# A change to a kernel

A Trainium2 kernel in raw Bass. Each change is traced through the code before it is run; then its result is given, and at the end why.

## The inputs

From the reference program:

~~~python
kernel_name = 'mk_adaln_ffn_d2_seqx_r4_790d44'
~~~

The reference program's inputs, by name, type and shape:

~~~text
x: float32 [4, 512, 512]
fside_BxSxS_0: float32 [4, 512, 512]
cond_512: float32 [4, 128]
L0_cond_w: float32 [512]
L0_cond_u: float32 [512]
L0_ffn_router_scale: float32 [512]
L0_ffn_gate_w: float32 [512, 8]
L0_ffn_gate_up: float32 [8, 512, 1024]
L0_ffn_down: float32 [8, 512, 512]
L0_ffn_per_expert_scale: float32 [8]
L1_cond_w: float32 [512]
L1_cond_u: float32 [512]
L1_ffn_Wg: float32 [512, 8]
L1_ffn_w1: float32 [8, 512, 2048]
L1_ffn_w2: float32 [8, 2048, 512]
~~~

## The kernel

This version passes the check below. Parts that the changes do not touch are left out, as marked.

~~~python
from contextlib import ExitStack
import numpy as np
import concourse.bass as bass
from concourse import mybir
F32 = mybir.dt.float32
F32R = mybir.dt.float32r
BF16 = mybir.dt.bfloat16
I32 = mybir.dt.int32
U32 = mybir.dt.uint32
ALU = mybir.AluOpType
ACT = mybir.ActivationFunctionType
AX = mybir.AxisListType
P = 128
B, T, D = 4, 512, 512
S = B * T
NT = S // P
KD = D // P
TB = T // P
E = 8
NQ = B * KD
# ... lines 21 to 26 left out
HROWS = S + P
# ... lines 28 to 32 left out
NTX = CAP // P
# ... lines 34 to 37 left out
NZ = 3
XRD = 2
E30 = float(np.exp(np.float64(30.0)))
CLIP = 30.0
assert NG * P == ROWS and 2 * S // P + E - 1 <= NG
ROUTE_A, ROUTE_B = NT // 2 + 2, NT // 2 + 5
ROUTE = ((0, 0, NT), (1, 0, NT // 2), (1, NT // 2, NT))
def static_wait(eng, sem, value):
# ... lines 46 to 52 stand in the diff
            return ctx.enter_context(nc.sbuf_tensor(name, shape, dt))
        def sem(name):
            return ctx.enter_context(nc.semaphore(name))
        hbuf = [nc.dram_tensor(f"hbuf{l}", (HROWS, D), F32, kind="Internal").ap() for l in range(2)]
# ... lines 57 to 59 left out
        ident = sb("ident", [P, P], F32)
# ... lines 61 to 83 left out
        gate = [par[:, 5 * KD + l * KD * E:5 * KD + (l + 1) * KD * E].rearrange("p (k e) -> p k e", k=KD)
                for l in range(2)]
        gate0s = sb("gate0s", [P, KD, E], F32)
        tsum = sb("tsum", [P, B], F32)
        tf = sb("tf", [P, B], F32)
        half = sb("half", [P, B], F32)
        gsc = sb("gsc", [P, B], F32)
        ew = sb("ew", [P, 2, KD], F32)
        dcy = sb("dcy", [P, 2, KD], F32)
        ssq = sb("ssq", [P, NT], F32)
        rms = sb("rms", [P, NT], F32)
        rstd = sb("rstd", [P, NT], F32)
        lgs = sb("lgs", [P, NT, E], F32)
# ... lines 97 to 113 left out
        first = sb("first", [P, 1], F32)
# ... lines 115 to 128 left out
        def at(kb, name, shape, dt):
            nbytes = int(np.prod(shape[1:])) * (2 if dt == BF16 else 4)
            off = int(kb * 1024)
# ... lines 132 to 149 stand in the diff
            return w[:, bass.ds(n, 1), :, :].rearrange("p o k f -> p (o k) f")
        wplace = cmp_m[:, :, :].rearrange("p e j -> p (e j)")[:, 0:NTAB].bitcast(I32)
        xr = [at(96 + 2 * i, f"xr{i}", [P, D], F32) for i in range(XRD)]
# ... lines 153 to 181 left out
        def w2c(w, p):
            return w[p][:, KD * HC:].rearrange("p (s d) -> p s d", s=2)
        bank = [ctx.enter_context(nc.psum_tensor(f"bank{i}", [P, 512], F32)) for i in range(8)]
# ... lines 185 to 190 stand in the diff
        GP, UP, TX, TA, YD, TRD = bank[0], bank[1], bank[2], bank[3], bank[4], bank[5]
        HB, TXF = [bank[5], bank[6]], bank[7]
        TXS = [bank[7], bank[6]]
# ... lines 194 to 200 stand in the diff
        s_hs = [sem(f"h_stored{i}") for i in range(2)]
        s_tab, s_more = sem("tile_tables"), sem("row_counts")
        s_oh, s_idxp, s_idx = sem("slot_one_hots"), sem("slot_tokens_summed"), sem("slot_tokens")
        s_wv, s_wtp, s_wt = sem("weight_terms"), sem("slot_weights_summed"), sem("slot_weights")
        s_const = sem("pool_constants")
# ... lines 206 to 222 stand in the diff
        s_ms, s_rms = sem("mean_square"), sem("rms")
        s_vr = sem("vector_routing_steps")
        s_ex = sem("router_exp")
# ... lines 226 to 239 left out
        c_ekv, c_nf, c_nb, c_df, c_db = (sem("D_" + n) for n in ("ekv", "nf", "nb", "df", "db"))
        c_dd, c_dv, c_s1, c_s2, c_den = (sem("D_" + n) for n in ("dd", "dv", "s1", "s2", "den"))
        c_num, c_rat, c_tr, c_rt, c_out = (sem("D_" + n) for n in ("num", "rat", "tr", "rt", "ratio_stored"))
# ... lines 243 to 253 left out
        end_c = [sem(f"routing_ended{l}") for l in range(2)]
        end_d = sem("layer0_ended")
        end_f = sem("layer1_ended")
        def stage_ended(eng, s, of=5):
            eng.drain().then_inc(s, 1)
            eng.wait_ge(s, of)
        block = ctx.enter_context(nc.Block())
        @block.sync
# ... lines 262 to 320 stand in the diff
                static_wait(sp, d_lgu, t - 1)
                sp.dma_start(rgu[p][:, :, :].rearrange("p k f -> p (k f)"),
                             gu[bass.ds(e, 1)].rearrange("o p f -> (o p) f"), cond=c,
                             bounds_check="skip_entire_dma").then_inc(d_rgu[p], 16)
            def load_dn(t, p):
                e = sp.value_load(eidi[0:1, bass.ds(t, 1)], min_val=0, max_val=E - 1)
                c = sp.value_load(chgi[0:1, bass.ds(t, 1)], min_val=0, max_val=1)
                static_wait(sp, d_ldn, t - 1)
# ... lines 329 to 393 left out
        def _(pl):
# ... lines 395 to 398 left out
            g.memset(ones[:, :], 1.0).then_inc(s_const, 1)
            g.memset(one8[:, :], 1.0).then_inc(s_const, 1)
            g.memset(tick[:, :], 0.0).then_inc(s_const, 1)
            g.iota(iota_i[:, :], [[1, P]], base=0, channel_multiplier=0).then_inc(s_const, 1)
            g.iota(part_i[:, :], [[0, 1]], base=0, channel_multiplier=1).then_inc(s_const, 1)
            pl.wait_ge(s_const, 7)
            g.affine_select(out=ident[:, :], in_=ident[:, :], compare_op=ALU.not_equal, fill=1.0, base=0,
                            pattern=[[-1, P]], channel_multiplier=1).then_inc(s_const, 1)
            g.affine_select(out=tri[:, :], in_=tri[:, :], compare_op=ALU.is_gt, fill=0.0, base=0,
                            pattern=[[1, P]], channel_multiplier=-1).then_inc(s_const, 1)
            g.tensor_copy(iota_t[:, :], iota_i[:, 0:NTAB]).then_inc(s_const, 1)
            g.tensor_copy(iota_c[:, :], iota_i[:, :]).then_inc(s_const, 1)
            g.tensor_copy(part[:, :], part_i[:, :]).then_inc(s_const, 1)
            pl.wait_ge(s_const, 12)
            g.tensor_copy(iota_e[:, :], iota_t[:, 0:E]).then_inc(s_const, 1)
            g.tensor_scalar(iota_m[:, :], iota_t[:, 0:NT], float(P), None, ALU.mult).then_inc(s_const, 1)
            g.tensor_scalar(padrow[:, :], part[:, :], float(S), None, ALU.add).then_inc(s_const, 1)
            for k in range(2):
                g.tensor_scalar(jrel[:, k * NT:(k + 1) * NT], iota_t[:, 0:NT], float(-NT), None, ALU.add)\
# ... lines 418 to 451 stand in the diff
                if t >= XRD:
                    pl.wait_ge(d_tx, t - XRD + 1)
                g.indirect_dma_start(xr[n][:, :], None, hbuf[0][:, :],
                                     bass.IndirectOffsetOnAxis(idx[0][:, t:t + 1], 0),
                                     bounds_check=HROWS - 1, oob_is_err=False).then_inc(d_xr[n], 16)
            def scatter_d(t):
                pl.wait_ge(d_ye, t + 1)
                if t >= 1:
                    pl.wait_ge(d_yo, 16 * t)
                g.indirect_dma_start(out[:, :], bass.IndirectOffsetOnAxis(idx[0][:, t:t + 1], 0), yb[t % 2][:, :], None,
                                     bounds_check=HROWS - 1, oob_is_err=True, compute_op=ALU.add).then_inc(d_yo, 16)
            for t in range(XRD + 1):
                gather_d(t)
            pl.wait_ge(s_xo, 16 * B)
            def lo_dn(t, p):
                c = pl.value_load(chgi[0:1, bass.ds(t, 1)], min_val=0, max_val=1)
                pl.wait_ge(d_hdn, t + 1)
                static_wait(pl, d_ldn, t)
# ... lines 470 to 483 left out
                    g.tensor_tensor(cD["e21"][:, :], cD["dd"][:, :], cD["kT"][:, :], ALU.mult).then_inc(c_dv, 1)
# ... lines 485 to 490 left out
                    g.tensor_tensor(cD["nf"][:, :], cD["nf"][:, :], cD["nb"][:, :], ALU.add).then_inc(c_s1, 1)
                    pl.wait_ge(c_db, i + 1)
                    g.tensor_tensor(cD["df"][:, :], cD["df"][:, :], cD["db"][:, :], ALU.add).then_inc(c_s2, 1)
                    pl.wait_ge(c_s2, i + 1)
                    g.tensor_tensor(cD["dd"][:, :], cD["df"][:, :], cD["dd"][:, :], ALU.add).then_inc(c_den, 1)
# ... lines 496 to 546 left out
                scatter_f(E - 1, j)
            pl.wait_ge(f_yo, 16 * NG)
            stage_ended(pl, end_f)
# ... lines 550 to 616 stand in the diff
                c = act.value_load(chgi[0:1, bass.ds(t, 1)], min_val=0, max_val=1)
                act.wait_ge(d_rgu[p], 16 * n_in)
                static_wait(act, d_gu, t - 1)
                static_wait(act, d_hgu, t)
# ... lines 621 to 624 left out
                s.activation(tick[0:1, 2:3], tick[0:1, 0:1], ACT.Copy).then_inc(d_hgu, 1)
            def hi_dn(t, p, n_in):
                c = act.value_load(chgi[0:1, bass.ds(t, 1)], min_val=0, max_val=1)
                act.wait_ge(d_rdn[p], 16 * n_in)
                static_wait(act, d_dn, t - 1)
                static_wait(act, d_hdn, t)
# ... lines 631 to 634 left out
                s.activation(tick[0:1, 4:5], tick[0:1, 0:1], ACT.Copy).then_inc(d_hdn, 1)
# ... lines 636 to 648 left out
            def stage_d(i, first, turn, nxt=True):
                for p in range(2):
# ... lines 651 to 660 left out
                    if p == 0 and turn:
                        act.wait_ge(c_tr, i - 1)
                        s.activation(rtb[:, :, :], quad(TRD), ACT.Copy).then_inc(c_rt, 1)
# ... lines 664 to 676 left out
            for j in range(NT):
                act.wait_ge(e_x[j % 8], 16 * (j // 8 + 1))
                if j >= 2:
# ... lines 680 to 689 stand in the diff
            hi_w(w1c, f_wh1, 0, 0, 1)
            stage_ended(act, end_c[1])
            softmax(2)
            hi_w(w2c, f_wh2, 0, 0, 1)
            def hi_xg(st, par_next, cols, txb):
                act.wait_ge(f_tx, st + 1)
                s.activation(XTh[:, par_next, :, cols], quad(txb), ACT.Copy).then_inc(f_xh, 1)
            def hi_h(f, p):
                act.wait_ge(f_h, f + 1)
                for h, (c, n) in enumerate(PART):
                    if h == 1:
                        static_wait(act, f_hl, 2 * f)
# ... lines 702 to 707 left out
            for G in range(NGRP):
# ... lines 709 to 726 left out
                if g == 3:
                    act.wait_ge(f_y, 4 * G + 4)
                    static_wait(act, f_yo, 16 * NTX * e)
                    for j in range(NTX):
                        s.activation(yo[j][:, :], bank[j][:, :], ACT.Copy,
                                     scale=wts[1][:, NTX * e + j:NTX * e + j + 1]).then_inc(f_ye, 1)
            stage_ended(act, end_f)
        @block.tensor
        def _(pe):
            m = nc.tensor
            def turn_rows(bank_, rows, np_=P, width=P):
# ... lines 738 to 766 stand in the diff
                m.matmul(RK[:, j0 * E:j1 * E], tri[:, :], msk[:, j0:j1, :].rearrange("p j e -> p (j e)"),
                         start=True, stop=False, skip_group_check=True)
                for j in range(j1 - 1):
# ... lines 770 to 777 left out
            def slot_tokens(n):
                l, j0, j1 = ROUTE[n]
                for k in range(2):
                    pe.wait_ge(s_oh, 2 * n + k + 1)
                    for j in range(j0, j1):
                        last = m.matmul(IDXB[l], ohlo[l][:, k, j, :],
                                        idxv[l][:, k, j, :, :].rearrange("p n g -> p (n g)"),
                                        start=(j0 == 0 and k == 0 and j == 0), stop=(j1 == NT and k == 1 and j == NT - 1),
                                        skip_group_check=True)
                if j1 == NT:
                    last.then_inc(s_idxp, 1)
            def slot_weights(n):
                l, j0, j1 = ROUTE[n]
                for k in range(2):
                    pe.wait_ge(s_wv, 2 * n + k + 1)
                    for j in range(j0, j1):
                        last = m.matmul(WTSB[l], ohlo[l][:, k, j, :],
                                        wtsv[l][:, k, j, :, :].rearrange("p n g -> p (n g)"),
                                        start=(j0 == 0 and k == 0 and j == 0), stop=(j1 == NT and k == 1 and j == NT - 1),
                                        skip_group_check=True)
# ... lines 798 to 838 left out
            def stage_d(i, first, turn, nxt=True):
# ... lines 840 to 847 left out
                if turn:
                    pe.wait_ge(c_rat, i - 1)
                    turn_rows(TRD, lambda j: cD["rat"][:, j * P:(j + 1) * P]).then_inc(c_tr, 1)
# ... lines 851 to 860 left out
            stage_d(NQ + 3, False, False, False)
            down(NG - 1, 1, *row_tile(NG - 1))
            stage_ended(pe, end_d)
# ... lines 864 to 872 stand in the diff
            slot_weights(1)
            stage_ended(pe, end_c[1])
            ranks(2)
            slot_tokens(2)
            slot_weights(2)
            def turn_xg(st, n, n_in, txb, before):
                pe.wait_ge(f_xg[n], 16 * n_in)
                static_wait(pe, f_xl, before)
                turn_rows(txb, lambda k: xg[n][:, k * P:(k + 1) * P]).then_inc(f_tx, 1)
            def hidden1(f, sub, wp, xp, four, five, not_four):
# ... lines 883 to 889 left out
                with pe.If(five):
                    static_wait(pe, f_hl, 2 * f)
# ... lines 892 to 897 left out
            def y_part(f, sub, wp, hp, zeroed, four, five, not_four):
# ... lines 899 to 901 left out
                def rows(j, c):
# ... lines 903 to 950 left out
                    stage_f(e, g, False, now, after)
                stage_f(e, 3, True, now, after)
            stage_ended(pe, end_f)
# ... lines 954 to 959 stand in the diff
            dve.wait_ge(s_aset, 1)
# ... lines 961 to 967 stand in the diff
                     .then_inc(s_vset, 1)
# ... lines 969 to 1040 stand in the diff
                ins.then_inc(s_vr, 1)
                dve.wait_ge(s_vr, steps[0])
            def over_e(a):
                return a.unsqueeze(2).to_broadcast([P, a.shape[1], E])
# ... lines 1045 to 1058 stand in the diff
                v.tensor_tensor(lgs[:, js, :], lgs[:, js, :], over_e(mx[:, js]), ALU.subtract).then_inc(s_lx, 1)
                dve.wait_ge(s_ex, n + 1)
                link(v.tensor_reduce(sm[:, js], ex[:, js, :], AX.X, ALU.add))
# ... lines 1062 to 1074 left out
                v.tensor_tensor(msk[:, js, :], oh[:, 0, js, :], oh[:, 1, js, :], ALU.add).then_inc(s_mk, 1)
            def place(n):
                l, j0, j1 = ROUTE[n]
# ... lines 1078 to 1131 left out
            def one_hots(n):
                l, j0, j1 = ROUTE[n]
# ... lines 1134 to 1157 left out
            def weight_parts(n):
                l, j0, j1 = ROUTE[n]
# ... lines 1160 to 1181 left out
            def weight_terms(n):
                l, j0, j1 = ROUTE[n]
# ... lines 1184 to 1189 left out
            def weights_of_slots(l):
                dve.wait_ge(s_wtp, l + 1)
                link(v.tensor_copy(wts[l][:, :], WTSB[l][:, 0:NG]))
                link(v.tensor_tensor(wts[l][:, :], wts[l][:, :], WTSB[l][:, NG:2 * NG], ALU.add))
                v.tensor_tensor(wts[l][:, :], wts[l][:, :], WTSB[l][:, 2 * NG:3 * NG], ALU.add).then_inc(s_wt, 1)
            stage_ended(dve, end_c[0])
# ... lines 1196 to 1201 stand in the diff
            def lo_gu(t, p, half):
                c = dve.value_load(chgi[0:1, bass.ds(t, 1)], min_val=0, max_val=1)
                ks = slice(half * KD // 2, (half + 1) * KD // 2)
                if half == 0:
                    dve.wait_ge(d_hgu, t + 1)
                static_wait(dve, d_lgu, t)
# ... lines 1208 to 1220 left out
                v.tensor_tensor(cD["df"][:, :], cD["ek"][:, :], cD["kT"][:, :], ALU.mult).then_inc(c_ekv, 1)
                static_wait(dve, c_dm, q)
                v.scalar_tensor_tensor(cD["dd"][:, :], cD["e21"][:, :], E30, cD["ek"][:, :],
                                       ALU.min, ALU.subtract).then_inc(c_dd, 1)
# ... lines 1225 to 1248 left out
                v.scalar_tensor_tensor(cD["rat"][:, :], cD["num"][:, :], -1.0, cD["inv"][:, :],
                                       ALU.mult, ALU.mult).then_inc(c_rat, 1)
# ... lines 1251 to 1324 left out
            for G in range(NGRP):
# ... lines 1326 to 1335 left out
                if g == 3 and e + 1 < E:
                    for j in range(NTX):
                        dve.wait_ge(f_ye, NTX * e + j + 1)
                        v.memset(bank[j][:, :], 0.0).then_inc(f_yz, 1)
            stage_ended(dve, end_f)
def kernel(x, fside_BxSxS_0, cond_512, L0_cond_w, L0_cond_u, L0_ffn_router_scale, L0_ffn_gate_w,
# ... lines 1342 to 1349 left out
    def blocks(a, k):
        a = np.asarray(a)
        return a.reshape(a.shape[0], k, P, a.shape[2]).transpose(0, 2, 1, 3).reshape(a.shape[0], P, -1)
    w1 = np.asarray(L1_ffn_w1).reshape(E, KD, P, NC1, HC).transpose(0, 3, 2, 1, 4).reshape(E * NC1, P, KD * HC)
# ... lines 1354 to 1359 stand in the diff
        "rowpar": np.concatenate([np.asarray(cond_512).reshape(-1), np.asarray(L0_ffn_per_expert_scale)]),
        "gu": blocks(L0_ffn_gate_up, KD),
        "dn": blocks(L0_ffn_down, KD),
# ... lines 1363 to 1372 left out
~~~

## The check

Each version is built for the chip and then run in the instruction-level simulator with its race detector on. The run must end, and the outputs must be finite and agree with the reference within bounds. A version can fail by a data race, a semaphore race, a deadlock, NaN or inf, wrong values, a read of memory that it has not written, or a refusal by the build. The simulator fills memory that was never written with NaN and refuses most reads of bytes that still belong to an earlier tile. The race detector takes semaphore waits and drains, with what follows from them, as order. Queue order serves between TensorE's matmuls and transposes, except in the row-tile case below; on another engine it does not order a compute instruction's write after an earlier compute instruction's read, whatever the distance. It also counts as data races, when nothing orders them, two engines on one PSUM bank and 32-partition quadrant, reads included; two matmuls from different row tiles of one tiling mode into one bank and quadrant; and two Pool instructions in which different Q7 cores both read or both write the same 16 partitions, the cores being counted from each operand's start partition. A wait on an engine's compute instruction covers its earlier compute instructions. Most reads of SBUF or PSUM bytes last written under another tensor's name are refused, padding included.

## Change 1, to the kernel above

~~~diff
--- before.py
+++ after.py
@@ -46,7 +46,7 @@
     if isinstance(value, int) and value <= 0:
         return
     eng.wait_ge(sem, value)
-def adaln_moe_kernel(nc, x, fs_t, params, rowpar, gu, dn, wc, out):
+def adaln_moe_kernel(nc, x, x_t, fs_t, params, rowpar, gu, dn, wc, out):
     ctx = ExitStack()
     with ctx:
         def sb(name, shape, dt):
@@ -132,18 +132,20 @@
             assert arena0 + off + nbytes <= nc.sbuf_usable_end, (name, off + nbytes, nc.sbuf_usable_end - arena0)
             return nc.alloc_sbuf_tensor_at(name, shape, dt, offset=arena0 + off)
         h_rows = at(0, "h_rows", [P, NT, D], F32)
-        x_rows = at(32, "x_rows", [P, NT, D], F32)
+        sgT = at(32, "sgT", [P, NQ, T], F32)
         zero = at(64, "zero", [P, D], F32)
         iota_i = at(66, "iota_i", [P, P], I32)
         cmp_t = at(68, "cmp_t", [P, NTAB, E], F32)
         a_at = 72
         cA = {}
-        for n, deep in (("kT", 2), ("e1", 2), ("e20", 2), ("e21", 2), ("ek", 2), ("ekv", 2), ("nb", 2), ("db", 2),
-                        ("dv", 2), ("rat", 2), ("nf", 4), ("df", 4), ("dd", 4), ("r0", 4)):
+        for n, deep in (("kT", 4), ("e1", 2), ("e20", 4), ("e21", 2), ("ek", 2), ("ekv", 2), ("e2k", 4), ("nf", 2),
+                        ("nb", 2), ("df", 2), ("db", 2), ("dm", 2), ("r0", 2), ("t", 2), ("hT", 4)):
             cA[n] = at(a_at, "A_" + n, [P, deep, T], F32)
             a_at += 2 * deep
-        hT = [at(a_at, "hT0", [P, 2, KD, P], F32), at(104, "hT1", [P, 2, KD, P], F32)]
-        sqj = at(a_at + 4, "sqj", [P, D], F32)
+        diag = at(a_at, "diag", [P, NQ, P], F32)
+        hT1 = at(104, "hT1", [P, 2, KD, P], F32)
+        sqj = at(a_at + 8, "sqj", [P, D], F32)
+        dec0 = at(a_at + 10, "dec0", [P, B, KD], F32)
         wgu = at(0, "wgu", [P, 4, KD, 2 * F0], F32R)
         wdn = at(64, "wdn", [P, 4, KD, D], F32R)
         def place_of(w, n):
@@ -185,6 +187,7 @@
         dec = bank[7][:, 0:2 * B * KD].rearrange("p (l b c) -> p l b c", l=2, b=B)
         TR = [bank[0], bank[1]]
         HTB = [bank[2], bank[3]]
+        NUM, DEN = [bank[2], bank[3]], [bank[5], bank[6]]
         LGS, RK, TOT = [bank[4], bank[4], bank[7]], bank[5], bank[6]
         IDXB = [bank[6][:, 128:128 + 2 * NG], bank[0][:, 0:2 * NG]]
         WTSB = [bank[6][:, 256:256 + 3 * NG], bank[1][:, 0:3 * NG]]
@@ -194,7 +197,7 @@
         def quad(bk):
             return bk[:, :].rearrange("p (k f) -> p k f", k=4)
         s_par = sem("params_in")
-        s_x = sem("x_in")
+        s_x = [sem(f"x_in{b}") for b in range(B)]
         s_zero = sem("zero_made")
         s_zout = sem("zero_filled")
         s_xo = sem("x_to_out")
@@ -206,17 +209,17 @@
         s_vset = sem("vector_setup_steps")
         s_aset = sem("scalar_setup_steps")
         s_sig = sem("sigmoid_x")
-        s_kin = [sem(f"k_in{i}") for i in range(2)]
+        s_kin = [sem(f"k_in{i}") for i in range(4)]
         s_e1, s_e20, s_e21 = sem("exp_k"), sem("exp_k_u0"), sem("exp_k_u1")
         s_eko = [sem(f"ek_stored{i}") for i in range(2)]
         s_euo = [sem(f"eu_stored{i}") for i in range(2)]
         s_ek, s_ekv = sem("ek_clipped"), sem("ekv_made")
         s_nf, s_nb, s_df, s_db = sem("num_forward"), sem("num_backward"), sem("den_forward"), sem("den_backward")
-        s_dd, s_dv = sem("bonus_den"), sem("bonus_num")
-        s_s1, s_s2, s_den = sem("num_sum"), sem("den_sum"), sem("den_made")
+        s_e2c, s_e2k = sem("bonus_clipped"), sem("bonus_num")
+        s_diag, s_dp, s_np = sem("decay_diagonal"), sem("den_summed"), sem("num_summed")
         s_dm, s_ln, s_r0, s_t, s_a = (sem(n) for n in ("den_bounded", "den_ln", "inverse", "den_inverse", "num_inverse"))
         c_dm, c_inv = sem("D_den_bounded"), sem("D_inverse")
-        s_num, s_rat, s_tr = sem("num_made"), sem("ratio_made"), sem("ratio_turned")
+        s_rat, s_hT, s_tr = sem("ratio_made"), sem("h_made"), sem("h_turned0")
         s_h = sem("h_part")
         s_ht, s_hte, s_lg = sem("h_turned"), sem("h_turned_copied"), sem("logits")
         s_sq = sem("h_squared")
@@ -262,59 +265,54 @@
         def _(sp):
             sp.dma_start(par[:, :], params).then_inc(s_par, 16)
             sp.dma_start(rowp[:, :], rowpar.partition_broadcast(P)).then_inc(s_par, 16)
-            def load_k(b, ct):
-                p, q = ct % 2, b * KD + ct
-                static_wait(sp, s_dv, q - 1)
-                static_wait(sp, s_e21, q - 1)
-                sp.dma_start(cA["kT"][:, p, :], fs_t[q]).then_inc(s_kin[p], 16)
-            def store_e(b, ct):
-                p, q = ct % 2, b * KD + ct
+            def load_k(q):
+                static_wait(sp, s_e2k, q - 3)
+                static_wait(sp, s_e21, q - 3)
+                sp.dma_start(cA["kT"][:, q % 4, :], fs_t[q]).then_inc(s_kin[q % 4], 16)
+            def store_e(q):
+                p = q % 2
                 sp.wait_ge(s_ek, q + 1)
                 sp.dma_start(ek_d[q], cA["ek"][:, p, :]).then_inc(s_eko[p], 16)
                 sp.wait_ge(s_e21, q + 1)
                 sp.dma_start(eu_d[q], cA["e21"][:, p, :]).then_inc(s_euo[p], 16)
             def load_x(b):
-                sp.dma_start(x_rows[:, b * TB:(b + 1) * TB, :], x[b * TB:(b + 1) * TB].rearrange("j p d -> p j d"))\
-                  .then_inc(s_x, 16)
-            load_k(0, 0)
-            load_k(0, 1)
-            load_x(0)
-            store_e(0, 0)
-            load_k(0, 2)
-            load_x(1)
-            store_e(0, 1)
-            load_k(0, 3)
-            load_x(2)
-            load_x(3)
-            sp.wait_ge(s_zero, 1)
-            for l in range(2):
-                sp.dma_start(hbuf[l][S:HROWS, :], zero[:, :]).then_inc(s_zout, 16)
-            sp.dma_start(out[S:HROWS, :], zero[:, :]).then_inc(s_zout, 16)
+                sp.dma_start(sgT[:, b * KD:(b + 1) * KD, :], x_t[b * KD:(b + 1) * KD].rearrange("q p t -> p q t"))\
+                  .then_inc(s_x[b], 16)
             def copy_x(b):
-                sp.dma_start(out[bass.ds(b * T, T), :], x[bass.ds(b * TB, TB)].rearrange("j p d -> (j p) d"))\
+                sp.dma_start(out[b * T:(b + 1) * T, :], x[b * TB:(b + 1) * TB].rearrange("j p d -> (j p) d"))\
                   .then_inc(s_xo, 16)
             def store_h(b):
                 sp.wait_ge(s_h, (b + 1) * KD)
-                sp.dma_start(hbuf[0][bass.ds(b * T, T), :].rearrange("(j p) d -> p j d", p=P),
-                             h_rows[:, bass.ds(b * TB, TB), :]).then_inc(s_hs[0], 16)
-            def stage_a(b):
-                for ct in range(KD):
-                    load_k(b, ct)
-                    store_e(b if ct >= 2 else b - 1, (ct + 2) % KD)
-                copy_x(b - 1)
-                store_h(b - 1)
-            with sp.Fori(1, B) as b:
-                stage_a(b)
-            store_e(B - 1, 2)
-            store_e(B - 1, 3)
-            copy_x(B - 1)
+                sp.dma_start(hbuf[0][b * T:(b + 1) * T, :].rearrange("(j p) d -> p j d", p=P),
+                             h_rows[:, b * TB:(b + 1) * TB, :]).then_inc(s_hs[0], 16)
+            load_k(0)
+            load_k(1)
+            load_x(0)
+            load_k(2)
+            load_x(1)
+            load_k(3)
+            for q in range(NQ):
+                b, ct = divmod(q, KD)
+                store_e(q)
+                if q + 4 < NQ:
+                    load_k(q + 4)
+                if q < 2:
+                    load_x(q + 2)
+                if q == 2:
+                    sp.wait_ge(s_zero, 1)
+                    for l in range(2):
+                        sp.dma_start(hbuf[l][S:HROWS, :], zero[:, :]).then_inc(s_zout, 16)
+                    sp.dma_start(out[S:HROWS, :], zero[:, :]).then_inc(s_zout, 16)
+                if ct == 3:
+                    copy_x(b)
+                    if b >= 1:
+                        store_h(b - 1)
             store_h(B - 1)
+            stage_ended(sp, end_c[0])
             for p in range(2):
                 sp.wait_ge(s_eko[p], 16 * NQ // 2)
                 sp.wait_ge(s_euo[p], 16 * NQ // 2)
-            sp.wait_ge(s_zout, 16 * NZ)
             sp.wait_ge(s_hs[0], 16 * B)
-            stage_ended(sp, end_c[0])
             def load_gu(t, p):
                 e = sp.value_load(eidi[0:1, bass.ds(t, 1)], min_val=0, max_val=E - 1)
                 c = sp.value_load(chgi[0:1, bass.ds(t, 1)], min_val=0, max_val=1)
@@ -418,34 +416,35 @@
                  .then_inc(s_const, 1)
             def carry_wait(c):
                 g.tensor_tensor(tick[0:1, c:c + 1], tick[0:1, 0:1], tick[0:1, 0:1], ALU.add)
-            def inverse_check(q, n):
+            def bonus(q):
+                p = q % 2
+                pl.wait_ge(s_e1, q + 1)
+                static_wait(pl, s_db, q - 1)
+                static_wait(pl, s_eko[p], 16 * (q // 2))
+                g.tensor_scalar(cA["ek"][:, p, :], cA["e1"][:, p, :], E30, None, ALU.min).then_inc(s_ek, 1)
+                static_wait(pl, s_nb, q - 1)
+                pl.wait_ge(s_ek, q + 1)
+                g.tensor_tensor(cA["ekv"][:, p, :], cA["ek"][:, p, :], cA["kT"][:, q % 4, :], ALU.mult)\
+                 .then_inc(s_ekv, 1)
+                pl.wait_ge(s_e20, q + 1)
+                g.tensor_scalar(cA["e20"][:, q % 4, :], cA["e20"][:, q % 4, :], E30, None, ALU.min).then_inc(s_e2c, 1)
+                static_wait(pl, s_np, q - 3)
+                pl.wait_ge(s_e2c, q + 1)
+                g.tensor_tensor(cA["e2k"][:, q % 4, :], cA["e20"][:, q % 4, :], cA["kT"][:, q % 4, :], ALU.mult)\
+                 .then_inc(s_e2k, 1)
+            def inverse_check(q):
                 pl.wait_ge(s_r0, q + 1)
-                g.tensor_tensor(cA["df"][:, n, :], cA["dd"][:, n, :], cA["r0"][:, n, :], ALU.mult).then_inc(s_t, 1)
-            def stage_a(b, first):
-                for ct in range(KD):
-                    p, q = ct % 2, b * KD + ct
-                    pl.wait_ge(s_dd, q + 1)
-                    static_wait(pl, s_num, q - 1)
-                    g.tensor_tensor(cA["dv"][:, p, :], cA["dd"][:, ct, :], cA["kT"][:, p, :], ALU.mult)\
-                     .then_inc(s_dv, 1)
-                    if not (first and ct < 2):
-                        inverse_check(q - 2, (ct + 2) % 4)
-                    pl.wait_ge(s_nb, q + 1)
-                    g.tensor_tensor(cA["nf"][:, ct, :], cA["nf"][:, ct, :], cA["nb"][:, p, :], ALU.add)\
-                     .then_inc(s_s1, 1)
-                    pl.wait_ge(s_db, q + 1)
-                    g.tensor_tensor(cA["df"][:, ct, :], cA["df"][:, ct, :], cA["db"][:, p, :], ALU.add)\
-                     .then_inc(s_s2, 1)
-                    pl.wait_ge(s_s2, q + 1)
-                    g.tensor_tensor(cA["dd"][:, ct, :], cA["df"][:, ct, :], cA["dd"][:, ct, :], ALU.add)\
-                     .then_inc(s_den, 1)
-            stage_a(0, True)
-            with pl.Fori(1, B) as b:
-                stage_a(b, False)
-            inverse_check(NQ - 2, 2)
-            inverse_check(NQ - 1, 3)
+                static_wait(pl, s_rat, q - 1)
+                g.tensor_tensor(cA["t"][:, q % 2, :], cA["dm"][:, q % 2, :], cA["r0"][:, q % 2, :], ALU.mult)\
+                 .then_inc(s_t, 1)
+            for q in range(NQ + 3):
+                if q >= 3:
+                    inverse_check(q - 3)
+                if q < NQ:
+                    bonus(q)
             stage_ended(pl, end_c[0])
             pl.wait_ge(s_tab, 5)
+            pl.wait_ge(s_zout, 16 * NZ)
             pl.wait_ge(s_idx, 1)
             def gather_d(t):
                 n = t % XRD
@@ -550,67 +549,82 @@
         @block.scalar
         def _(act):
             s = nc.scalar
-            act.wait_ge(s_vset, 1)
+            act.wait_ge(s_vset, 2)
             s.activation(tf[:, :], tsum[:, :], ACT.Sigmoid).then_inc(s_aset, 1)
             act.wait_ge(s_par, 32)
             for l in range(2):
                 s.activation(ew[:, l, :], w_col[l], ACT.Exp).then_inc(s_aset, 1)
             act.wait_ge(s_aset, 3)
             s.activation(dcy[:, :, :], ew[:, :, :], ACT.Exp, scale=-1.0).then_inc(s_aset, 1)
-            def route_tile(l, j, n):
-                p = n % 2
-                act.wait_ge(s_ht, NT * l + j + 1)
-                s.activation(hT[l][:, p, :, :], quad(HTB[p]), ACT.Copy).then_inc(s_hte, 1)
-                if l == 0:
-                    static_wait(act, s_sq, j)
-                    s.activation(sqj[:, :], h_rows[:, j, :], ACT.Square, accum_out=ssq[:, bass.ds(j, 1)])\
-                     .then_inc(s_sq, 1)
-            def exps(b, ct):
-                p, q = ct % 2, b * KD + ct
-                act.wait_ge(s_kin[p], 16 * (2 * b + ct // 2 + 1))
-                static_wait(act, s_ekv, q - 1)
-                s.activation(cA["e1"][:, p, :], cA["kT"][:, p, :], ACT.Exp).then_inc(s_e1, 1)
-                static_wait(act, s_dd, q - 1)
-                s.activation(cA["e20"][:, p, :], cA["kT"][:, p, :], ACT.Exp,
+            def route_tile(j):
+                act.wait_ge(s_ht, j + 1)
+                s.activation(hT1[:, j % 2, :, :], quad(HTB[j % 2]), ACT.Copy).then_inc(s_hte, 1)
+            def exps(q):
+                p, ct = q % 2, q % KD
+                act.wait_ge(s_kin[q % 4], 16 * (q // 4 + 1))
+                static_wait(act, s_ek, q - 1)
+                s.activation(cA["e1"][:, p, :], cA["kT"][:, q % 4, :], ACT.Exp).then_inc(s_e1, 1)
+                static_wait(act, s_dp, q - 3)
+                static_wait(act, s_e2k, q - 3)
+                s.activation(cA["e20"][:, q % 4, :], cA["kT"][:, q % 4, :], ACT.Exp,
                              bias=u_col[0][:, ct:ct + 1]).then_inc(s_e20, 1)
-                static_wait(act, s_euo[p], 16 * (2 * b + ct // 2))
-                s.activation(cA["e21"][:, p, :], cA["kT"][:, p, :], ACT.Exp,
+                static_wait(act, s_euo[p], 16 * (q // 2))
+                s.activation(cA["e21"][:, p, :], cA["kT"][:, q % 4, :], ACT.Exp,
                              bias=u_col[1][:, ct:ct + 1]).then_inc(s_e21, 1)
-            def first_inverse(q, n):
+            def diagonal(q):
+                b, ct = divmod(q, KD)
+                s.activation(diag[:, q, :], ident[:, :], ACT.Copy, scale=dec0[:, b, ct:ct + 1]).then_inc(s_diag, 1)
+            def sigmoid_x(b):
+                act.wait_ge(s_x[b], 16)
+                s.activation(sgT[:, b * KD:(b + 1) * KD, :], sgT[:, b * KD:(b + 1) * KD, :], ACT.Sigmoid)\
+                 .then_inc(s_sig, 1)
+            def first_inverse(q):
                 act.wait_ge(s_dm, q + 1)
-                s.activation(cA["r0"][:, n, :], cA["dd"][:, n, :], ACT.Ln).then_inc(s_ln, 1)
+                static_wait(act, s_t, q - 1)
+                static_wait(act, s_a, q - 1)
+                s.activation(cA["r0"][:, q % 2, :], cA["dm"][:, q % 2, :], ACT.Ln).then_inc(s_ln, 1)
                 act.wait_ge(s_ln, q + 1)
-                s.activation(cA["r0"][:, n, :], cA["r0"][:, n, :], ACT.Exp, scale=-1.0).then_inc(s_r0, 1)
-            def stage_a(b):
-                s.preload_act_table_set("natural_log_exp_and_others")
-                for ct in range(KD):
-                    q = b * KD + ct
-                    exps(b, ct)
-                    if not isinstance(b, int) or q >= 2:
-                        first_inverse(q - 2, (ct + 2) % 4)
-                    if not isinstance(b, int) or q >= 7:
-                        route_tile(0, q - 7, (ct + 1) % 2)
-                    if isinstance(b, int) and q == 3:
-                        act.wait_ge(s_x, 16 * B)
-                        for c in range(4):
-                            s.activation(x_rows[:, 4 * c:4 * c + 4, :], x_rows[:, 4 * c:4 * c + 4, :], ACT.Sigmoid)\
-                             .then_inc(s_sig, 1)
-            stage_a(0)
-            stage_a(1)
-            with act.Fori(2, B) as b:
-                stage_a(b)
+                s.activation(cA["r0"][:, q % 2, :], cA["r0"][:, q % 2, :], ACT.Exp, scale=-1.0).then_inc(s_r0, 1)
+            def h_part(q):
+                b, ct = divmod(q, KD)
+                act.wait_ge(s_tr, q + 1)
+                s.activation(h_rows[:, b * TB:(b + 1) * TB, ct * P:(ct + 1) * P], quad(TR[q % 2]), ACT.Copy)\
+                 .then_inc(s_h, 1)
+            def square(j):
+                act.wait_ge(s_h, j // TB * KD + KD)
+                static_wait(act, s_sq, j)
+                s.activation(sqj[:, :], h_rows[:, j, :], ACT.Square, accum_out=ssq[:, j:j + 1]).then_inc(s_sq, 1)
             s.preload_act_table_set("natural_log_exp_and_others")
-            first_inverse(NQ - 2, 2)
-            first_inverse(NQ - 1, 3)
-            for j in range(NQ - 7, NT):
-                route_tile(0, j, j)
+            exps(0)
+            exps(1)
+            act.wait_ge(s_const, 8)
+            act.wait_ge(s_vset, 17)
+            for n in range(NQ + 3):
+                if n + 2 < NQ:
+                    exps(n + 2)
+                if n < NQ:
+                    diagonal(n)
+                if n in (1, 5):
+                    for b in range(n // 2, n // 2 + 2):
+                        sigmoid_x(b)
+                    s.preload_act_table_set("natural_log_exp_and_others")
+                if 1 <= n <= NQ:
+                    first_inverse(n - 1)
+                if n >= 3:
+                    h_part(n - 3)
+                if n >= 7:
+                    square(n - 7)
+            for j in range(NQ - 4, NT):
+                square(j)
             def softmax(n):
                 l, j0, j1 = ROUTE[n]
                 act.wait_ge(s_lx, n + 1)
                 s.activation(ex[:, j0:j1, :], lgs[:, j0:j1, :], ACT.Exp).then_inc(s_ex, 1)
             stage_ended(act, end_c[0])
             act.wait_ge(s_ms, 1)
-            s.activation(rms[:, :], rstd[:, :], ACT.Sqrt).then_inc(s_rms, 1)
+            s.activation(rms[:, :], rstd[:, :], ACT.Ln).then_inc(s_rms, 1)
+            act.wait_ge(s_rms, 1)
+            s.activation(rms[:, :], rms[:, :], ACT.Exp, scale=-0.5).then_inc(s_rms, 1)
             softmax(0)
             act.wait_ge(s_tab, 5)
             def hi_gu(t, p, n_in):
@@ -680,10 +694,10 @@
                     act.wait_ge(e_h, j - 1)
                 s.activation(sgx[j % 2][:, :], xin[j % 8][:, :], ACT.Sigmoid).then_inc(e_sg, 1)
                 if j >= 1:
-                    route_tile(1, j - 1, j - 1)
+                    route_tile(j - 1)
                 if j == ROUTE_A:
                     softmax(1)
-            route_tile(1, NT - 1, NT - 1)
+            route_tile(NT - 1)
             def hi_w(half_of, wh_sem, c, p, n_in):
                 act.wait_ge(f_w[p], 16 * n_in)
                 s.activation(half_of(wch, p), half_of(wrw, p), ACT.Copy).then_inc(wh_sem, 1)
@@ -738,29 +752,49 @@
                 for k in range(KD):
                     last = m.transpose(bank_[:, k * width:(k + 1) * width], rows(k), ident[0:np_, 0:np_])
                 return last
-            def turn_h(l, j):
-                static_wait(pe, s_hte, NT * l + j - 1)
+            def turn_h(j):
+                static_wait(pe, s_hte, j - 1)
                 turn_rows(HTB[j % 2], lambda k: h_rows[:, j, k * P:(k + 1) * P]).then_inc(s_ht, 1)
-            def logits(l, j):
-                pe.wait_ge(s_hte, NT * l + j + 1)
-                w = gate0s if l == 0 else gate[1]
-                LG = LGS[0 if l == 0 else 1 if j < NT // 2 else 2]
+            def logits(j):
+                pe.wait_ge(s_hte, j + 1)
+                LG = LGS[1 if j < NT // 2 else 2]
                 for k in range(KD):
-                    last = m.matmul(LG[:, j * E:(j + 1) * E], hT[l][:, j % 2, k, :], w[:, k, :],
+                    last = m.matmul(LG[:, j * E:(j + 1) * E], hT1[:, j % 2, k, :], gate[1][:, k, :],
                                     start=(k == 0), stop=(k == KD - 1))
                 last.then_inc(s_lg, 1)
             pe.wait_ge(s_const, 17)
-            pe.wait_ge(s_vset, 15)
-            for q in range(NQ + 8):
-                if 7 <= q < NT + 7:
-                    pe.wait_ge(s_h, (q - 7) // TB * KD + KD)
-                    turn_h(0, q - 7)
-                if 2 <= q < NQ + 2:
-                    pe.wait_ge(s_rat, q - 1)
-                    static_wait(pe, s_h, q - 3)
-                    turn_rows(TR[q % 2], lambda j: cA["rat"][:, q % 2, j * P:(j + 1) * P]).then_inc(s_tr, 1)
-                if q >= 8:
-                    logits(0, q - 8)
+            pe.wait_ge(s_vset, 17)
+            def sums(q):
+                p = q % 2
+                for sum_, own, s_own, fwd, s_fwd, bwd, s_bwd, s_free, s_sum in (
+                        (DEN[p], "e20", s_e2c, "df", s_df, "db", s_db, s_dm, s_dp),
+                        (NUM[p], "e2k", s_e2k, "nf", s_nf, "nb", s_nb, s_hT, s_np)):
+                    static_wait(pe, s_free, q - 1)
+                    pe.wait_ge(s_own, q + 1)
+                    m.matmul(sum_[:, :], ident[:, :], cA[own][:, q % 4, :], start=True, stop=False,
+                             skip_group_check=True)
+                    pe.wait_ge(s_fwd, q + 1)
+                    m.matmul(sum_[:, :], ident[:, :], cA[fwd][:, p, :], start=False, stop=False,
+                             skip_group_check=True)
+                    pe.wait_ge(s_diag, q + 1)
+                    pe.wait_ge(s_bwd, q + 1)
+                    m.matmul(sum_[:, 0:T - 1], diag[:, q, :], cA[bwd][:, p, 1:T], start=False, stop=True,
+                             skip_group_check=True).then_inc(s_sum, 1)
+            def logits_and_rows(q):
+                b, ct = divmod(q, KD)
+                pe.wait_ge(s_hT, q + 1)
+                for j in range(TB):
+                    n = b * TB + j
+                    last = m.matmul(LGS[0][:, n * E:(n + 1) * E], cA["hT"][:, q % 4, j * P:(j + 1) * P],
+                                    gate0s[:, ct, :], start=(q == 0 and j == 0), stop=False, skip_group_check=True)
+                last.then_inc(s_lg, 1)
+                static_wait(pe, s_h, q - 1)
+                turn_rows(TR[q % 2], lambda j: cA["hT"][:, q % 4, j * P:(j + 1) * P]).then_inc(s_tr, 1)
+            for q in range(NQ + 3):
+                if q >= 3:
+                    logits_and_rows(q - 3)
+                if q < NQ:
+                    sums(q)
             def ranks(n):
                 l, j0, j1 = ROUTE[n]
                 pe.wait_ge(s_mk, n + 1)
@@ -864,9 +898,9 @@
             for j in range(NT + 1):
                 if j < NT:
                     pe.wait_ge(e_h, j + 1)
-                    turn_h(1, j)
+                    turn_h(j)
                 if j >= 1:
-                    logits(1, j - 1)
+                    logits(j - 1)
                 if j == ROUTE_B - 2:
                     ranks(1)
             slot_tokens(1)
@@ -954,6 +988,7 @@
         @block.vector
         def _(dve):
             v = nc.vector
+            v.memset(LGS[0][:, 0:NT * E], 0.0).then_inc(s_vset, 1)
             dve.wait_ge(s_par, 32)
             v.tensor_reduce(tsum[:, :], rowp[:, 0:B * P].rearrange("p (b t) -> p b t", b=B), AX.X, ALU.add)\
              .then_inc(s_vset, 1)
@@ -961,7 +996,9 @@
             v.tensor_scalar(half[:, :], tf[:, :], 0.5, 0.5, ALU.mult, ALU.add).then_inc(s_vset, 1)
             v.tensor_scalar(gsc[:, :], tf[:, :], -0.2, -0.8, ALU.mult, ALU.add).then_inc(s_vset, 1)
             dve.wait_ge(s_aset, 4)
-            dve.wait_ge(s_vset, 3)
+            dve.wait_ge(s_vset, 4)
+            v.tensor_tensor(dec0[:, :, :], dcy[:, 0, :].unsqueeze(1).to_broadcast([P, B, KD]),
+                            half[:, :].unsqueeze(2).to_broadcast([P, B, KD]), ALU.mult).then_inc(s_vset, 1)
             for l in range(2):
                 for b in range(B):
                     v.tensor_scalar(dec[:, l, b, :], dcy[:, l, :], half[:, b:b + 1], None, ALU.mult)\
@@ -969,72 +1006,58 @@
             for k in range(KD):
                 v.tensor_scalar(gate0s[:, k, :], gate[0][:, k, :], rs_col[:, k:k + 1], float(D) ** -0.5,
                                 ALU.mult, ALU.mult).then_inc(s_vset, 1)
-            dve.wait_ge(s_vset, 15)
+            dve.wait_ge(s_vset, 17)
             def scan(dst, src, d, reverse):
                 st = slice(None, None, -1) if reverse else slice(None)
                 return v.tensor_tensor_scan(dst[:, st], d.to_broadcast([P, T]), src[:, st], 0.0,
                                             ALU.mult, ALU.add)
-            def scans(b, ct):
-                p, q = ct % 2, b * KD + ct
-                d = dec[:, 0, :, :].rearrange("p b c -> p (b c)")[:, bass.ds(q, 1)]
-                dve.wait_ge(s_e1, q + 1)
-                static_wait(dve, s_eko[p], 16 * (2 * b + ct // 2))
-                v.tensor_scalar(cA["ek"][:, p, :], cA["e1"][:, p, :], E30, None, ALU.min).then_inc(s_ek, 1)
-                v.scalar_tensor_tensor(cA["ekv"][:, p, :], cA["e1"][:, p, :], E30, cA["kT"][:, p, :],
-                                       ALU.min, ALU.mult).then_inc(s_ekv, 1)
+            def num_scan(q, way, reverse, done):
+                dve.wait_ge(s_ekv, q + 1)
+                static_wait(dve, s_np, q - 1)
+                b, ct = divmod(q, KD)
+                scan(cA[way][:, q % 2, :], cA["ekv"][:, q % 2, :], dec[:, 0, b, ct:ct + 1], reverse).then_inc(done, 1)
+            def den_scan(q, way, reverse, done):
                 dve.wait_ge(s_ek, q + 1)
-                dve.wait_ge(s_e20, q + 1)
-                v.scalar_tensor_tensor(cA["dd"][:, ct, :], cA["e20"][:, p, :], E30, cA["ek"][:, p, :],
-                                       ALU.min, ALU.subtract).then_inc(s_dd, 1)
-                dve.wait_ge(s_ekv, q + 1)
-                scan(cA["nf"][:, ct, :], cA["ekv"][:, p, :], d, False).then_inc(s_nf, 1)
-                scan(cA["nb"][:, p, :], cA["ekv"][:, p, :], d, True).then_inc(s_nb, 1)
-                scan(cA["df"][:, ct, :], cA["ek"][:, p, :], d, False).then_inc(s_df, 1)
-                scan(cA["db"][:, p, :], cA["ek"][:, p, :], d, True).then_inc(s_db, 1)
-            def num_den(q, ct):
-                dve.wait_ge(s_s1, q + 1)
-                v.tensor_tensor(cA["nf"][:, ct, :], cA["nf"][:, ct, :], cA["dv"][:, ct % 2, :], ALU.add)\
-                 .then_inc(s_num, 1)
-                dve.wait_ge(s_den, q + 1)
-                v.tensor_scalar(cA["dd"][:, ct, :], cA["dd"][:, ct, :], 1e-8, None, ALU.max).then_inc(s_dm, 1)
-            def ratio(q, ct):
+                static_wait(dve, s_dp, q - 1)
+                b, ct = divmod(q, KD)
+                scan(cA[way][:, q % 2, :], cA["ek"][:, q % 2, :], dec[:, 0, b, ct:ct + 1], reverse).then_inc(done, 1)
+            def bound_a(q):
+                dve.wait_ge(s_dp, q + 1)
+                static_wait(dve, s_ln, q - 1)
+                static_wait(dve, s_t, q - 1)
+                v.tensor_scalar(cA["dm"][:, q % 2, :], DEN[q % 2][:, :], 1e-8, None, ALU.max).then_inc(s_dm, 1)
+            def num_inverse(q):
+                dve.wait_ge(s_np, q + 1)
                 dve.wait_ge(s_r0, q + 1)
-                dve.wait_ge(s_num, q + 1)
-                v.tensor_tensor(cA["nf"][:, ct, :], cA["nf"][:, ct, :], cA["r0"][:, ct, :], ALU.mult).then_inc(s_a, 1)
+                v.tensor_tensor(NUM[q % 2][:, :], NUM[q % 2][:, :], cA["r0"][:, q % 2, :], ALU.mult).then_inc(s_a, 1)
+            def ratio_a(q):
                 dve.wait_ge(s_a, q + 1)
                 dve.wait_ge(s_t, q + 1)
-                v.scalar_tensor_tensor(cA["rat"][:, ct % 2, :], cA["df"][:, ct, :], 2.0, cA["nf"][:, ct, :],
+                v.scalar_tensor_tensor(NUM[q % 2][:, :], cA["t"][:, q % 2, :], 2.0, NUM[q % 2][:, :],
                                        ALU.subtract, ALU.mult).then_inc(s_rat, 1)
-            def h_part(b, ct):
-                q = b * KD + ct
-                dve.wait_ge(s_tr, q + 1)
-                rows = bass.ds(b * TB, TB)
-                v.scalar_tensor_tensor(h_rows[:, rows, ct * P:(ct + 1) * P], x_rows[:, rows, ct * P:(ct + 1) * P],
-                                       gsc[:, bass.ds(b, 1)], quad(TR[ct % 2]), ALU.mult, ALU.mult)\
-                 .then_inc(s_h, 1)
-            def stage_a(b, first):
-                for ct in range(KD):
-                    q = b * KD + ct
-                    scans(b, ct)
-                    if not (first and ct < 1):
-                        num_den(q - 1, (ct + 3) % 4)
-                    if not (first and ct < 2):
-                        ratio(q - 2, (ct + 2) % 4)
-                    if ct >= 3:
-                        if first:
-                            dve.wait_ge(s_sig, 4)
-                        h_part(b, ct - 3)
-                    elif not first:
-                        h_part(b - 1, ct + 1)
-            stage_a(0, True)
-            with dve.Fori(1, B) as b:
-                stage_a(b, False)
-            num_den(NQ - 1, 3)
-            ratio(NQ - 2, 2)
-            h_part(B - 1, 1)
-            ratio(NQ - 1, 3)
-            h_part(B - 1, 2)
-            h_part(B - 1, 3)
+            def h_made(q):
+                dve.wait_ge(s_rat, q + 1)
+                dve.wait_ge(s_sig, q // KD + 1)
+                static_wait(dve, s_tr, q - 3)
+                v.scalar_tensor_tensor(cA["hT"][:, q % 4, :], NUM[q % 2][:, :], gsc[:, q // KD:q // KD + 1],
+                                       sgT[:, q, :], ALU.mult, ALU.mult).then_inc(s_hT, 1)
+            for n in range(NQ + 2):
+                if n < NQ:
+                    num_scan(n, "nf", False, s_nf)
+                if n >= 2:
+                    num_inverse(n - 2)
+                if n < NQ:
+                    num_scan(n, "nb", True, s_nb)
+                if 1 <= n <= NQ:
+                    bound_a(n - 1)
+                if n < NQ:
+                    den_scan(n, "df", False, s_df)
+                if n >= 2:
+                    ratio_a(n - 2)
+                if n < NQ:
+                    den_scan(n, "db", True, s_db)
+                if n >= 2:
+                    h_made(n - 2)
             steps = [0]
             def link(ins):
                 steps[0] += 1
@@ -1045,14 +1068,13 @@
             def choose(n):
                 l, j0, j1 = ROUTE[n]
                 js, nj = slice(j0, j1), j1 - j0
-                dve.wait_ge(s_lg, NT * l + j1)
+                dve.wait_ge(s_lg, NQ if l == 0 else NQ + j1)
                 lg = LGS[n][:, j0 * E:j1 * E].rearrange("p (j e) -> p j e", e=E)
                 if l == 0:
                     dve.wait_ge(s_sq, NT)
                     v.tensor_scalar(rstd[:, :], ssq[:, :], 1.0 / D, 1e-6, ALU.mult, ALU.add).then_inc(s_ms, 1)
-                    dve.wait_ge(s_rms, 1)
-                    link(v.reciprocal(rstd[:, :], rms[:, :]))
-                    link(v.tensor_tensor(lgs[:, :, :], lg, over_e(rstd[:, :]), ALU.mult))
+                    dve.wait_ge(s_rms, 2)
+                    link(v.tensor_tensor(lgs[:, :, :], lg, over_e(rms[:, :]), ALU.mult))
                 else:
                     link(v.tensor_copy(lgs[:, js, :], lg))
                 link(v.tensor_reduce(mx[:, js], lgs[:, js, :], AX.X, ALU.max))
@@ -1196,6 +1218,7 @@
             choose(0)
             weight_parts(0)
             place(0)
+            dve.wait_ge(s_hs[0], 16 * B)
             one_hots(0)
             tokens_of_slots(0)
             weight_terms(0)
@@ -1354,6 +1377,7 @@
     w2 = blocks(np.asarray(L1_ffn_w2).reshape(E * NC1, HC, D), HC // P)
     arrays = {
         "x": np.asarray(x).reshape(NT, P, D),
+        "x_t": np.asarray(x).transpose(0, 2, 1).reshape(NQ, P, T),
         "fs_t": np.asarray(fside_BxSxS_0).transpose(0, 2, 1).reshape(NQ, P, T),
         "params": np.concatenate([cols(L0_cond_w), cols(L0_cond_u), cols(L1_cond_w), cols(L1_cond_u),
                                   cols(L0_ffn_router_scale), gates(L0_ffn_gate_w), gates(L1_ffn_Wg)], axis=1),
~~~

### Trace

1. The hunks in order.
- The signature and arrays gain `x_t`.
- The arena: `sgT` replaces `x_rows` at 32 KiB, the cA list gets new names and depths, and `diag`, `hT1`, `sqj` and `dec0` are placed.
- PSUM: `NUM` takes banks 2 and 3, `DEN` banks 5 and 6.
- Semaphores: `s_x` per batch, four `s_kin`, new `s_e2c`, `s_e2k`, `s_diag`, `s_dp`, `s_np`, `s_hT`.
- SP: loops unrolled, `stage_ended` moved ahead of the store waits, the `s_zout` wait dropped.
- Pool: `bonus` and `inverse_check`; the `s_zout` wait now precedes the gathers.
- ACT: diagonals, sigmoids, `h_part`, squares, and Ln/Exp for the rms.
- PE: `sums` and `logits_and_rows`, with the layer argument dropped from `turn_h` and `logits`.
- DVE: a memset of LGS[0], `dec0`, new scans, the ratio in PSUM, `choose` using `rms`, and a wait on `s_hs[0]` before `one_hots`.

2. Arithmetic. Is the sum unchanged? Before, it was forward + backward + (e20 - ek)·k. The backward scan gives nb[t] = d·nb[t+1] + ekv[t], so nf[t] + nb[t] - ekv[t] equals nf[t] + d·nb[t+1]. `diag[:, q, :]` against `cA[bwd][:, p, 1:T]` into columns 0 to T-2 supplies that term. The last column has no successor, so it needs none. `(t - 2)` is negative, and `gsc` is negative too. The value stands.

3. Setup counts. `s_vset`: memset 1, tsum 2, half 3, gsc 4, dec0 5, eight dec to 13, four gates to 17. The waits of 2, 4 and 17 agree. `dec0` reads `half` after the wait for 4 and `dcy` after `s_aset` 4. ACT needs `ident`, the eighth `s_const` increment, and waits for 8. These close.

4. The logits bank. Only q=0, j=0 has `start=True`; it clears the bank's written bits. Columns of n = 1..15 first meet clear bits at ct=0 and overwrite, then add for ct 1 to 3. No other group with a start enters bank 4 meanwhile. The memset comes before PE's `s_vset` 17. `choose(0)` waits for `s_lg` 16, which is NQ; layer 1 waits NQ + j1, and `turn_h`/`logits` add 16 more. Closed.

5. PSUM sharing. For q=5, DEN[1] is rewritten after `s_dm` >= 4, so `bound_a(3)` has read it. NUM[1] waits `s_hT` >= 4, so `h_made(3)` is done. TR[1] waits `s_h` >= 4, so ACT's `h_part(3)` is done. The first trips need none, and q=15 waits for 14 in the same form. DVE takes one PSUM tensor per instruction: NUM with `r0`, `t` or `sgT`. fp32 writes into PSUM are legal. Pool touches only SBUF.

6. Ring reuse in SBUF.
- `kT[q%4]`: `load_k(q)` waits `s_e2k` and `s_e21` at q-3, which cover Pool's and ACT's readers of q-4.
- `e20`: ACT waits `s_dp` and `s_e2k` at q-3.
- `e2k`: Pool waits `s_np` at q-3.
- `ek`: Pool waits `s_db` at q-1, and `s_eko[p]` at 16·(q//2), which covers the store of q-2.
- `ekv`: `s_nb` at q-1, and the forward scan precedes the backward one on DVE.
- `nf`/`nb` and `df`/`db`: `s_np` and `s_dp` at q-1.
- `dm`: `s_ln` and `s_t`; `r0`: `s_t` and `s_a`; `t`: `s_rat`; `hT`: `s_tr` at q-3, the transposes following the logits on PE.
All hold during the loop.

7. Deadlock. Take n=6. ACT `exps(8)` needs `s_ek` 7, from `bonus(6)`, which follows `inverse_check(3)`, fed by ACT n=4. DVE `ratio_a(4)` needs `s_t` 5, from Pool trip 7 ahead of `bonus(7)`; that needs `r0` of q=4 from ACT n=5. PE `sums(5)` needs DVE trip 5 only, and `h_part(3)` needs `h_made(3)` of DVE trip 5. SP at q=7 stores batch 0 after `s_h` 4, reached at ACT n=6, whose `exps(8)` uses a k loaded at SP q=4 and stores issued by SP q=6. The sigmoids at n=1 and n=5 have their loads issued by SP q=1. At n=18 only q=15 remains. No cycle.

8. Squares. At n=7, `square(0)` needs `s_h` 4 and `h_part(4)` is already issued. At n=18 j is 11; the loop from 12 finishes. The rms Ln and Exp are linked by `s_rms` 1, and DVE waits for 2. Closed.

9. Space. The depths add to 38 slots of 2 KiB, so `a_at` ends at 72 + 76 = 148. `diag` ends at 156, `sqj` (from `a_at + 8`) at 158, and `dec0` adds 64 bytes. The base and the resident tiles are partly left out, so the total cannot be formed.

10. The moved waits. Who may overwrite a buffer whose store is still open? Offsets: `kT` 72-80, `e1` 80-84, `e20` 84-92, `e21` 92-96, `ek` 96-100 KiB. The next stage has `xr = [at(96 + 2 * i, ...)]`, so xr0 is 96-98 and xr1 is 98-100: exactly ek slots 0 and 1. In the old layout `ek` lay at 88-92 and 96-100 held `nb`, which no DMA read.

11. The last reads of `ek` are `sp.dma_start(ek_d[q], cA["ek"][:, p, :])` for q=14 and 15. Their completions bring `s_eko[0]` and `s_eko[1]` to 128. Pool's last `s_eko` waits are `16 * (q // 2)` = 112 for both parities, so they cover stores up to q=13. The full wait, `sp.wait_ge(s_eko[p], 16 * NQ // 2)`, now stands on SP after `stage_ended(sp, end_c[0])`, so the barrier no longer carries it to Pool.

12. Is there another path? `gather_d(0)` writes `xr[0]` after `s_tab` 5, `s_zout` 48 and `s_idx` 1. `s_zout` belongs to zero stores issued at q=2. `s_idx` comes after DVE's `s_hs[0]` 64, which shows that the h stores landed. Those follow the ek stores on SP's queue, but the Trainium skill's DMA page says completion is not FIFO per issuing engine and that only a DMA's own full semaphore shows it done. SP's drain waits for SP, not for that semaphore; the old code also had its explicit waits ahead of this same drain. The producer of `s_tab` is left out; an SP source after the new waits would close the gap, but no printed line shows one.

13. Other overwrites. `wgu` and `wdn` cover h_rows and e21; their fills depend on SP loads issued after the moved waits. DVE's new wait protects h_rows before `one_hots`. The gathers' hbuf rows are covered by `s_hs[0]` and `s_zout`. Only xr over ek stays open.

14. Weighing: the arithmetic, the rings and the pipeline order close. The one fault found is that the first gathers write 96-100 KiB with no wait on the last two ek stores reading it. It is a missing order, so a race detector would report it even if the stores finish early in time. What keeps some doubt is whether queue order before the `s_hs[0]` wait, or the drain, is credited, and the unseen `s_tab` lines. The forecast is a data race.

Verdict before the run: it fails with a data race (chance of passing: 36 in 100).

### Result

The version passed the check. It also gave the right result on a Trainium2 chip.

## Why change 1 passed

A near version failed with a semaphore race:

~~~text
SemaphoreRace: Activation (I-5580) waits for semaphore $122 k_in0 >= 16, which can be met by SP (I-157) (incremented it to 16) and also by SP (I-160) (incremented it to 32): on hardware the wait may pass after either.
~~~

From that version to this one (the hunks that bear on the fault; 7 others are left out):

~~~diff
--- before.py
+++ after.py
@@ -210,5 +210,5 @@
         s_aset = sem("scalar_setup_steps")
         s_sig = sem("sigmoid_x")
-        s_kin = [sem(f"k_in{i}") for i in range(2)]
+        s_kin = [sem(f"k_in{i}") for i in range(4)]
         s_e1, s_e20, s_e21 = sem("exp_k"), sem("exp_k_u0"), sem("exp_k_u1")
         s_eko = [sem(f"ek_stored{i}") for i in range(2)]
@@ -269,5 +269,5 @@
                 static_wait(sp, s_e2k, q - 3)
                 static_wait(sp, s_e21, q - 3)
-                sp.dma_start(cA["kT"][:, q % 4, :], fs_t[q]).then_inc(s_kin[q % 2], 16)
+                sp.dma_start(cA["kT"][:, q % 4, :], fs_t[q]).then_inc(s_kin[q % 4], 16)
             def store_e(q):
                 p = q % 2
@@ -562,5 +562,5 @@
             def exps(q):
                 p, ct = q % 2, q % KD
-                act.wait_ge(s_kin[p], 16 * (q // 2 + 1))
+                act.wait_ge(s_kin[q % 4], 16 * (q // 4 + 1))
                 static_wait(act, s_ek, q - 1)
                 s.activation(cA["e1"][:, p, :], cA["kT"][:, q % 4, :], ACT.Exp).then_inc(s_e1, 1)
~~~

The easiest place to break is the prefetch of `kT`. SP issues `load_k(0)` to `load_k(3)` with no wait between them, since `static_wait` returns for values of 0 or less. In the near version loads 0 and 2 both raised `k_in0`, and the message says the wait for 16 can be met by I-157 (to 16) or I-160 (to 32); these are likely loads 0 and 2. The DMA page gives the chip side: partial increments of two DMAs in flight can fill one count before the first has landed.

The lines that hold are `.then_inc(s_kin[q % 4], 16)` and `act.wait_ge(s_kin[q % 4], 16 * (q // 4 + 1))`. The next user of `s_kin[0]` is `load_k(4)`, which waits for `s_e21` >= 1. ACT raises that after its own wait for 16, so 32 cannot come early.

The reuse of `ek` by `xr` also has an order. DVE waits for `s_hs[0]` at `16 * B` = 64 before `one_hots(0)`, and Pool waits for `s_idx`, which by the trace follows that wait; the line that raises it is left out. The DMA page says that when a later descriptor completes in one queue of one engine, an earlier one has finished reading. The last h store spans 128 partitions, so all 16 engines, behind the `ek` stores on SP. That the detector credits the same chain is likely, not shown.

The trace in hindsight. Step 12 went wrong. It wrote that "completion is not FIFO per issuing engine" and took the `ek` stores as still open. The hazard there is a write after the stores' reads, and the same DMA page guarantees the earlier read within a queue of an engine. Counting engines for `store_h(B - 1)`, 128 partitions and so k = 16, would have shown that `s_hs[0]` >= 64 covers the reads of `ek`. The end of step 13 ("Only xr over ek stays open"), the missing order claimed in step 14 and the verdict repeat this error.

Step 6 covered reuse of the `kT` bytes but never its semaphore. No step tested whether two loads in flight share one `s_kin`, the risk that the near run exposed.

Step 7 says that `sums(5)` "needs DVE trip 5 only". It also waits for Pool's `s_e2c` and `s_e2k` at 6 and ACT's `s_diag` at 6. Those come from `bonus(5)` and `diagonal(5)`, so no cycle follows. The offsets in steps 9 and 10 recount correctly.

To carry over. When a prefetch is deepened, check that two DMAs in flight never share a semaphore whose intermediate count is waited for. When a completion wait is moved, ask whether the hazard is on the DMA's read or its write, and whether a later full wait on the same queue and the same engines covers the read.
